# A change to a kernel

A Trainium2 kernel in Tile for eight cores. Each change is traced through the code before it is run; then its result is given, and at the end why.

## The inputs

From the reference program:

~~~python
kernel_name = 'mk_seq_postln_d1_jaxref_r8_e3c83c'
~~~

The reference program's inputs, by name, type and shape, before any split over the cores:

~~~text
L0_attn_hidden_states: bfloat16 [8, 512, 256]
L0_attn_W_qkvz: bfloat16 [256, 12288]
L0_attn_W_ba: bfloat16 [256, 64]
L0_attn_conv_weight: bfloat16 [8192, 4]
L0_attn_A_log: bfloat16 [32]
L0_attn_dt_bias: bfloat16 [32]
L0_attn_norm_weight: bfloat16 [128]
L0_attn_W_out: bfloat16 [4096, 256]
L0_ffn_W_up: bfloat16 [1024, 256]
L0_ffn_W_gate: bfloat16 [1024, 256]
L0_ffn_W_down: bfloat16 [256, 1024]
~~~

## The kernel

This version passes the check below.

~~~python
import concourse.bass as bass
import concourse.tile as tile
from concourse import mybir
BF = mybir.dt.bfloat16
F32 = mybir.dt.float32
ALU = mybir.AluOpType
AF = mybir.ActivationFunctionType
AX = mybir.AxisListType
NK, NV, D, S, C = 16, 32, 128, 512, 4
KHG = 2
NG = NK // KHG
HG = 2 * KHG
def input_shard_spec():
    return {"L0_attn_hidden_states": (("core_a", "core_b", "hbm"), None, None)}
def bc(ap, axis, n):
    a = ap.unsqueeze(axis)
    shp = list(a.shape)
    shp[axis] = n
    return a.to_broadcast(shp)
def kernel(tc, ins, outs):
    nc = tc.nc
    V, A, G, PE, SP = nc.vector, nc.scalar, nc.gpsimd, nc.tensor, nc.sync
    x_d = ins["L0_attn_hidden_states"]
    wq_d = ins["L0_attn_W_qkvz"]
    wba_d = ins["L0_attn_W_ba"]
    cw_d = ins["L0_attn_conv_weight"]
    al_d = ins["L0_attn_A_log"]
    dtb_d = ins["L0_attn_dt_bias"]
    nw_d = ins["L0_attn_norm_weight"]
    wo_d = ins["L0_attn_W_out"]
    wu_d, wg_d, wd_d = ins["L0_ffn_W_up"], ins["L0_ffn_W_gate"], ins["L0_ffn_W_down"]
    out = outs[0]
    from contextlib import ExitStack
    with ExitStack() as es:
        cst = es.enter_context(tc.tile_pool(name="cst", bufs=1))
        wrk = es.enter_context(tc.tile_pool(name="wrk", bufs=2))
        grp = es.enter_context(tc.tile_pool(name="grp", bufs=2))
        dr = es.enter_context(tc.tile_pool(name="dr", bufs=1, space=bass.MemoryType.DRAM))
        pp = es.enter_context(tc.tile_pool(name="pp", bufs=2, space=bass.MemoryType.PSUM))
        def ps(tag, dt=F32, n=512):
            if tag in "AB":
                tag = "F"
            return pp.tile([128, n], dt, tag=tag, name="ps" + tag, bufs={"F": 4, "I": 2, "S": 2}[tag])
        chain = [None]
        def ordered(i):
            if chain[0] is not None:
                tc.add_manual_dep(i.ins, chain[0].ins.name,
                                  mybir.DependencyInfo(mybir.DependencyClass.NoSync, mybir.DependencyReason.DATA),
                                  reason="act table order")
            chain[0] = i
            return i
        def after(i, j):
            if j is not None:
                tc.add_manual_dep(i.ins, j.ins.name,
                                  mybir.DependencyInfo(mybir.DependencyClass.NoSync, mybir.DependencyReason.DATA),
                                  reason="engine order")
            return i
        xtok = grp.tile([128, C, 256], BF, tag="og", name="xtok", bufs=3)
        SP.dma_start(xtok[:], x_d[0].rearrange("(c p) d -> p c d", p=128))
        wba = cst.tile([128, 2, 64], BF, name="wba")
        SP.dma_start(wba[:], wba_d.rearrange("(k p) n -> p k n", p=128))
        cwn = wrk.tile([64, 512], BF, tag="sq", name="cwn", bufs=4)
        SP.dma_start(cwn[:], cw_d.rearrange("(n p) j -> n (p j)", p=128))
        alog = cst.tile([32, 1], BF, name="alog")
        SP.dma_start(alog[:], al_d.rearrange("(h o) -> h o", o=1))
        dtb = cst.tile([32, 1], BF, name="dtb")
        SP.dma_start(dtb[:], dtb_d.rearrange("(h o) -> h o", o=1))
        nw = cst.tile([128, 1], BF, name="nw")
        SP.dma_start(nw[:], nw_d.rearrange("(h o) -> h o", o=1))
        wq_v = wq_d.rearrange("(k p) (h n) -> p k h n", p=128, h=NK)
        wo_v = wo_d.rearrange("(h p) n -> p h n", p=128)
        identf = cst.tile([128, 128], F32, name="identf")
        ident = cst.tile([128, 128], BF, name="ident")
        G.memset(identf[:], 1.0)
        G.affine_select(identf[:], identf[:], pattern=[[1, 128]], compare_op=ALU.is_equal,
                        fill=0.0, base=0, channel_multiplier=-1)
        V.tensor_copy(ident[:], identf[:])
        i32f = cst.tile([128, 32], F32, name="i32f")
        V.tensor_add(i32f[:], identf[:, 0:32], identf[:, 32:64])
        V.tensor_add(i32f[:], i32f[:], identf[:, 64:96])
        V.tensor_add(i32f[:], i32f[:], identf[:, 96:128])
        i32c = cst.tile([128, 32], BF, name="i32c")
        V.tensor_copy(i32c[:], i32f[:])
        eps6 = cst.tile([128, 1], F32, name="eps6")
        V.memset(eps6[:], 1e-6)
        eps5 = cst.tile([128, 1], F32, name="eps5")
        V.memset(eps5[:], 1e-5)
        onesf = cst.tile([128, 128], F32, name="onesf")
        V.memset(onesf[:], 1.0)
        one1 = cst.tile([128, 1], F32, name="one1")
        V.memset(one1[:], 1.0)
        selq = cst.tile([128, 2, HG], BF, name="selq")
        V.memset(selq[:], 0.0)
        for kl in range(KHG):
            V.memset(selq[:, kl, 2 * kl:2 * kl + 2], 1.0)
        onesb = cst.tile([128, 128], BF, name="onesb")
        V.memset(onesb[:], 1.0)
        sel1 = cst.tile([128, 16], BF, name="sel1")
        V.memset(sel1[:], 0.0)
        V.memset(sel1[:, 8:9], 1.0)
        msk = cst.tile([128, 5, 32], BF, name="msk")
        blk = cst.tile([128, 6, 32], F32, name="blk")
        for li in range(6):
            b = 1 << li
            nb = 128 // b
            full = wrk.tile([128, 128], F32, tag="mfull", name="mfull")
            V.memset(full[:], 1.0)
            G.affine_select(full[:], full[:], pattern=[[-b, nb], [0, b]], compare_op=ALU.is_ge,
                            fill=0.0, base=0, channel_multiplier=1)
            G.affine_select(full[:], full[:], pattern=[[b, nb], [0, b]], compare_op=ALU.is_ge,
                            fill=0.0, base=b - 1, channel_multiplier=-1)
            V.tensor_add(blk[:, li, :], full[:, 0:32], full[:, 32:64])
            V.tensor_add(blk[:, li, :], blk[:, li, :], full[:, 64:96])
            V.tensor_add(blk[:, li, :], blk[:, li, :], full[:, 96:128])
        lowf = wrk.tile([128, 128], F32, tag="mfull", name="lowf")
        V.memset(lowf[:], 1.0)
        G.affine_select(lowf[:], lowf[:], pattern=[[-1, 128]], compare_op=ALU.is_ge,
                        fill=0.0, base=-1, channel_multiplier=1)
        low = cst.tile([128, 32], F32, name="low")
        for q in range(4):
            V.tensor_copy(low[32 * q:32 * q + 32, :], lowf[32 * q:32 * q + 32, 32 * q:32 * q + 32])
        for li in range(5):
            m0 = wrk.tile([128, 32], F32, tag="m0", name="m0")
            V.tensor_sub(m0[:], blk[:, li + 1, :], blk[:, li, :])
            V.tensor_mul(m0[:], m0[:], low[:])
            V.tensor_sub(msk[:, li, :], i32f[:], m0[:])
        cmask = cst.tile([128, C, 128], BF, name="cmask")
        V.memset(cmask[:], 0.0)
        G.affine_select(cmask[:], cmask[:], pattern=[[0, C], [1, 128]], compare_op=ALU.is_ge,
                        fill=-1e30, base=0, channel_multiplier=-1)
        Ls, Rs = [], []
        for i in range(2):
            L = cst.tile([128, S], BF, name="L%d" % i)
            R = cst.tile([128, S], BF, name="R%d" % i)
            V.memset(L[:], 1.0)
            V.memset(R[:], 1.0)
            Ls.append(L)
            Rs.append(R)
        xT = cst.tile([128, 2, S], BF, name="xT")
        for k in range(2):
            p = ps("B", BF)
            for c in range(C):
                PE.transpose(p[:, 128 * c:128 * c + 128], xtok[:, c, 128 * k:128 * k + 128], ident[:])
            V.tensor_copy(xT[:, k, :], p[:])
        cw = cst.tile([128, 64, 4], F32, name="cw")
        p = ps("B", BF)
        for j in range(4):
            PE.transpose(p[:, 64 * j:64 * j + 64], cwn[:, j:512:4], ident[0:64, 0:64])
        V.tensor_copy(cw[:].rearrange("p n j -> p j n"), p[:, 0:256].rearrange("p (j n) -> p j n", j=4))
        def project(w):
            p = ps("A")
            for k in range(2):
                PE.matmul(p[:], lhsT=w[:, k, :], rhs=xT[:, k, :], start=(k == 0), stop=(k == 1))
            return p
        npre = [0]
        def pre_tile(p):
            pre = wrk.tile([128, S + 4], BF, tag="pre", name="pre", bufs=3)
            G.memset(pre[:, 0:3], 0.0)
            if True:
                A.activation(pre[:, 3:3 + S], p[:], AF.Copy)
            else:
                V.tensor_copy(pre[:, 3:3 + S], p[:])
            npre[0] += 1
            return pre
        def diags(n):
            dg = wrk.tile([128, 4, 128], BF, tag="dg", name="dg", bufs=3)
            G.affine_select(dg[:], bc(cw[:, n, :], 2, 128), pattern=[[0, 4], [1, 128]], compare_op=ALU.is_equal,
                            fill=0.0, base=0, channel_multiplier=-1)
            return dg
        nwf = cst.tile([128, 1], F32, name="nwf")
        V.tensor_copy(nwf[:], nw[:])
        dtbf = cst.tile([32, 1], F32, name="dtbf")
        negA = cst.tile([32, 1], F32, name="negA")
        wbr = cst.tile([128, 2, 2, NK, 2], BF, name="wbr")
        onesr = cst.tile([32, 128], F32, name="onesr")
        GLBh = cst.tile([128, NV, C], F32, name="GLBh")
        GLB = GLBh[:].rearrange("p h c -> p c h")
        sS = cst.tile([128, C, NV], F32, name="sS")
        ktS = cst.tile([128, C, NV], F32, name="ktS")
        gdec = cst.tile([128, C, NV], F32, name="gdec")
        gl_d = dr.tile([32, C], F32, name="gl_d")
        hml_d = dr.tile([NV, 2, 3, S], BF, name="hml_d")
        eq_d = dr.tile([NV, S], BF, name="eq_d")
        mark = {"qkvz": None}
        def gates():
            V.tensor_copy(dtbf[:], dtb[:])
            ordered(A.activation(negA[:], alog[:], AF.Exp))
            V.tensor_scalar(negA[:], negA[:], -1.0, None, ALU.mult)
            for w in range(2):
                V.tensor_copy(wbr[:, :, w, :, :],
                              wba[:].rearrange("p k (h w) -> p k h w", w=4)[:, :, :, 2 * w:2 * w + 2])
            wbf = wbr[:].rearrange("p k w h r -> p k w (h r)")
            pa, pb = ps("S"), ps("S")
            for w, p_ in ((1, pa), (0, pb)):
                for k in range(2):
                    PE.matmul(p_[0:32, :], lhsT=wbf[:, k, w, :], rhs=xT[:, k, :], start=(k == 0), stop=(k == 1))
            ez = [grp.tile([128, 2, S], F32, tag="PA", name="e%d" % i, bufs=3) for i in range(2)]
            ab = ez[0][0:32, :, :]
            sp = ez[1][0:32, :, :]
            qq = grp.tile([128, S], F32, tag="ktok", name="qq")
            Q = qq[0:64, :]
            Gc = Q[0:32, :]
            V.tensor_scalar(ab[:, 0, :], pa[0:32, :], dtbf[:], None, ALU.add)
            V.tensor_scalar(ab[:, 1, :], pb[0:32, :], -1.0, None, ALU.mult)
            ordered(A.activation(sp, ab, AF.Abs))
            ordered(A.activation(sp, sp, AF.Exp, scale=-1.0))
            ordered(A.activation(sp, sp, AF.Ln, bias=one1[0:32, :]))
            V.scalar_tensor_tensor(sp, ab, 0.0, sp, ALU.max, ALU.add)
            tcc = sp[:, 0, :]
            V.tensor_scalar(tcc, tcc, negA[:], None, ALU.mult)
            V.memset(onesr[:], 1.0)
            for c in range(C):
                V.tensor_tensor_scan(Gc[:, 128 * c:128 * c + 128], onesr[:], tcc[:, 128 * c:128 * c + 128],
                                     0.0, ALU.mult, ALU.add)
            SP.dma_start(gl_d[:], Gc.rearrange("h (c t) -> h c t", c=C)[:, :, 127])
            SP.dma_start(GLBh[:], gl_d[:].unsqueeze(0).to_broadcast([128, NV, C]))
            V.scalar_tensor_tensor(Q[32:64, :], Gc, -1.0, sp[:, 1, :], ALU.mult, ALU.subtract)
            hml = grp.tile([64, 3, S], BF, tag="og", name="hml", bufs=3)
            rem = wrk.tile([64, S], F32, tag="rl", name="rem", bufs=1)[:]
            V.tensor_copy(hml[:, 0, :], Q)
            V.tensor_sub(rem, Q, hml[:, 0, :])
            V.tensor_copy(hml[:, 1, :], rem)
            V.tensor_sub(rem, rem, hml[:, 1, :])
            mark["hml"] = V.tensor_copy(hml[:, 2, :], rem)
            for q in range(2):
                SP.dma_start(hml_d[:, q], hml[32 * q:32 * q + 32, :, :])
            return Q
        def gates_b(Q):
            Gc = Q[0:32, :]
            eqs = wrk.tile([32, S], BF, tag="sq", name="eqs", bufs=4)
            ordered(A.activation(eqs[:], Gc, AF.Exp))
            SP.dma_start(eq_d[:], eqs[:])
            QT = grp.tile([128, C, 64], F32, tag="og", name="QT", bufs=3)
            p = ps("A")
            for c in range(C):
                PE.transpose(p[:, 64 * c:64 * c + 64], Q[:, 128 * c:128 * c + 128], identf[0:64, 0:64])
            A.copy(QT[:], p[:, 0:256].rearrange("p (c t) -> p c t", c=C))
            ordered(A.activation(sS[:], QT[:, :, 0:32], AF.Exp))
            V.tensor_scalar(sS[:], sS[:], -1.0, None, ALU.mult)
            V.tensor_add(ktS[:], GLB, QT[:, :, 32:64])
            ordered(A.activation(ktS[:], ktS[:], AF.Exp))
            ordered(A.activation(gdec[:], GLB, AF.Exp))
        bigbd = cst.tile([128, 5, 16, 128], BF, name="bigbd")
        TTFs = [bigbd[:, 0 + i] for i in range(2)]
        PBDs = [bigbd[:, 2 + i] for i in range(2)]
        TBD = bigbd[:, 4]
        TA = cst.tile([64, 16, 64], BF, name="TA")
        st = [dict() for _ in range(NG)]
        def load_w(g):
            wqk = wrk.tile([128, 2, KHG, 768], BF, tag="wqk", name="wqk")
            for k in range(2):
                (A if g < 2 else SP).dma_start(wqk[:, k], wq_v[:, k, KHG * g:KHG * g + KHG, :])
            st[g]["w"] = wqk
        def stage_qkvz(g, qk=True, vz=True):
            d = st[g]
            wqk = d["w"]
            if qk:
                kq = grp.tile([128, KHG, C, 2, 128], BF, tag="kq", name="kq", bufs=3)
                d["kq"] = kq
            if vz:
                v = grp.tile([128, C, HG, 128], BF, tag="v", name="v", bufs=3)
                zs = grp.tile([128, HG, S], BF, tag="zs", name="zs", bufs=3)
                d["v"], d["zs"] = v, zs
            sqs = []
            units = []
            for w, (off, t0) in enumerate(((128, NK), (0, 0)) if qk else ()):
                for kl in range(KHG):
                    units.append(("qk", kl, w, wqk[:, :, kl, off:off + 128], t0 + KHG * g + kl))
            for hl in range(HG if vz else 0):
                kl, r = hl // 2, hl % 2
                units.append(("v", hl, 0, wqk[:, :, kl, 256 + 128 * r:384 + 128 * r],
                              2 * NK + 2 * (KHG * g + kl) + r))
                units.append(("z", hl, 0, wqk[:, :, kl, 512 + 128 * r:640 + 128 * r], None))
            def proj(u):
                p = project(u[3])
                if u[0] == "z":
                    return p, None
                return pre_tile(p), diags(u[4])
            def conv(u, pre, dg):
                kind, a, w = u[0], u[1], u[2]
                if kind == "z":
                    ordered(A.activation(zs[:, a, :], pre[:], AF.Silu))
                    return
                p2 = ps("B")
                if kind == "qk":
                    for j in range(4):
                        PE.matmul(p2[:], lhsT=dg[:, j, :], rhs=pre[:, j:j + S], start=(j == 0), stop=(j == 3))
                    ordered(A.activation(kq[:, a, :, w, :], p2[:].rearrange("p (c t) -> p c t", c=C), AF.Silu))
                    sq = wrk.tile([128, C, 128], BF, tag="qsq" if w else "ksq", name="sq", bufs=2)
                    mark["sq"] = G.tensor_tensor(sq[:], kq[:, a, :, w, :], kq[:, a, :, w, :], ALU.mult)
                    sqs.append(sq)
                    return
                for c in range(C):
                    for j in range(4):
                        mark["qkvz"] = PE.matmul(p2[:, 128 * c:128 * c + 128], lhsT=pre[:, 128 * c + j:128 * c + j + 128],
                                  rhs=dg[:, j, :], start=(j == 0), stop=(j == 3))
                ordered(A.activation(v[:, :, a, :], p2[:].rearrange("p (c d) -> p c d", c=C), AF.Silu))
            prev = None
            for i, u in enumerate(units):
                cur = (u,) + proj(u)
                if prev is not None:
                    conv(*prev)
                prev = cur
                yield
            conv(*prev)
            if qk:
                d["ksq"], d["qsq"] = sqs[0:KHG], sqs[KHG:]
        def stage_qe(g):
            pq = ps("A")
            for j in range(KHG):
                PE.matmul(pq[0:HG, :], lhsT=selq[:, j, :], rhs=st[g]["qsq"][j][:],
                          start=(j == 0), stop=(j == KHG - 1))
            qe = wrk.tile([HG, S], BF, tag="qe", name="qe", bufs=4)
            V.tensor_scalar(qe[:], pq[0:HG, :], 1.28e-4, 1.28e-10, ALU.mult, ALU.add)
            st[g]["qe"] = qe
        def stage_norm(g):
            d = st[g]
            RK = wrk.tile([128, KHG, S], BF, tag="RK", name="RK", bufs=1)
            for kl in range(KHG):
                p = ps("A")
                PE.matmul(p[:], lhsT=onesb[:], rhs=d["ksq"][kl][:], start=True, stop=True)
                lk = wrk.tile([128, S], F32, tag="lk", name="lk", bufs=1)
                ordered(A.activation(lk[:], p[:], AF.Ln, bias=eps6[:]))
                ordered(A.activation(RK[:, kl, :], lk[:], AF.Exp, scale=-0.5))
                kv = d["kq"][:, kl, :, 0, :]
                V.tensor_mul(kv, kv, RK[:, kl, :].rearrange("p (c t) -> p c t", c=C))
                yield
        def stage_prep(g):
            d = st[g]
            kq = d["kq"]
            hs = slice(HG * g, HG * g + HG)
            EQ = grp.tile([128, HG, S], BF, tag="EQ", name="EQ")
            d["EQ"] = EQ
            SP.dma_start(EQ[:], eq_d[hs, :].unsqueeze(0).to_broadcast([128, HG, S]))
            for k in range(KHG):
                for r in range(2):
                    eq = EQ[:, 2 * k + r, :].rearrange("p (c t) -> p c t", c=C)
                    G.tensor_tensor(eq, eq, kq[:, k, :, 1, :], ALU.mult)
            ktok = grp.tile([128, C, KHG, 128], BF, tag="ktok", name="ktok")
            d["ktok"] = ktok
            for k in range(KHG):
                pt = ps("B", BF)
                for c in range(C):
                    PE.transpose(pt[:, 128 * c:128 * c + 128], kq[:, k, c, 0, :], ident[:])
                A.activation(ktok[:, :, k, :], pt[:].rearrange("p (c d) -> p c d", c=C), AF.Copy)
                yield
        def stage_rows(g):
            L, R = Ls[g % 2], Rs[g % 2]
            for hl in range(HG):
                b0 = 32 * hl
                SP.dma_start(L[b0 + 3:b0 + 6, :], hml_d[HG * g + hl, 1])
                SP.dma_start(R[b0:b0 + 3, :], hml_d[HG * g + hl, 0])
        def stage_e(g):
            d = st[g]
            kq = d["kq"]
            L, R = Ls[g % 2], Rs[g % 2]
            PM = grp.tile([128, C, HG, 128], BF, tag="PM", name="PM")
            PA = grp.tile([128, C, HG, 128], BF, tag="PA", name="PA", bufs=3)
            d["PM"], d["PA"] = PM, PA
            Es = []
            for k in range(KHG):
                pes = [ps("A") for r in range(2)]
                for r in range(2):
                    PE.matmul(pes[r][:], lhsT=ident[:], rhs=cmask[:].rearrange("p c t -> p (c t)"),
                              start=True, stop=False)
                for c in range(C):
                    for r in range(2):
                        b0 = 32 * (2 * k + r)
                        cs = slice(128 * c, 128 * c + 128)
                        PE.matmul(pes[r][:, cs], lhsT=L[b0:b0 + 6, cs], rhs=R[b0:b0 + 6, cs],
                                  start=False, stop=(c == C - 1), tile_position=(b0, 0))
                for r in range(2):
                    Eb = wrk.tile([128, C, 128], BF, tag="Eb", name="Eb", bufs=4)
                    ordered(A.activation(Eb[:], pes[r][:].rearrange("p (c t) -> p c t", c=C), AF.Exp))
                    Es.append(Eb)
                yield
            PMu = PM[:].rearrange("p c h t -> p (c h) t")
            PBD = PBDs[g % 2]
            for cp in range(2):
                c2 = slice(2 * cp, 2 * cp + 2)
                for k in range(KHG):
                    pk = ps("B")
                    pkv = pk[:].rearrange("p (c m t) -> p c m t", c=2, m=2)
                    for ci in range(2):
                        c = 2 * cp + ci
                        PE.matmul(pk[:, 256 * ci:256 * ci + 256], lhsT=kq[:, k, c, 0, :],
                                  rhs=kq[:, k, c, :, :], start=True, stop=True)
                    for r in range(2):
                        hl = 2 * k + r
                        V.tensor_mul(PM[:, c2, hl, :], pkv[:, :, 0, :], Es[hl][:, c2, :])
                        mark["e"] = V.tensor_mul(PA[:, c2, hl, :], pkv[:, :, 1, :], Es[hl][:, c2, :])
                    yield
                us = slice(8 * cp, 8 * cp + 8)
                for q in range(4):
                    qs = slice(32 * q, 32 * q + 32)
                    G.affine_select(PBD[qs, us, qs], PMu[qs, us, qs], pattern=[[0, 8], [1, 32]],
                                    compare_op=ALU.not_equal, fill=1.0, base=0, channel_multiplier=-1)
        NU = 2 * HG
        def stage_inv(g, hf):
            d = st[g]
            us = slice(NU * hf, NU * hf + NU)
            PMu = d["PM"][:].rearrange("p c h t -> p (c h) t")[:, us]
            PBD, TTF, TB, TAh = PBDs[g % 2][:, us], TTFs[g % 2][:, us], TBD[:, us], TA[:, us]
            uv = lambda p_: p_.rearrange("p (u t) -> p u t", u=NU)
            T = None
            for li in range(5):
                pr = ps("I")
                for u in range(NU):
                    PE.matmul(pr[:, 32 * u:32 * u + 32], lhsT=PBD[:, u, :], rhs=(i32c[:] if T is None else T[:, u, :]),
                              start=True, stop=True)
                Rm = wrk.tile([128, NU, 32], BF, tag="Rm", name="Rm", bufs=4)
                V.tensor_mul(Rm[:], uv(pr[:, 0:256]), bc(msk[:, li, :], 1, NU))
                if T is None:
                    T = Rm
                else:
                    pt = ps("I")
                    for u in range(NU):
                        PE.matmul(pt[:, 32 * u:32 * u + 32], lhsT=TB[:, u, :], rhs=Rm[:, u, :], start=True, stop=True)
                    T = wrk.tile([128, NU, 32], BF, tag="T", name="T", bufs=4)
                    A.activation(T[:], uv(pt[:, 0:256]), AF.Copy)
                TT = wrk.tile([128, NU, 32], BF, tag="TT", name="TT", bufs=4)
                V.transpose(TT[:].rearrange("p u t -> p (u t)"), T[:].rearrange("p u t -> p (u t)"))
                dst = TB if li < 4 else TTF
                for q in range(4):
                    qs = slice(32 * q, 32 * q + 32)
                    V.tensor_copy(dst[qs, :, qs], TT[qs, :, :])
                yield
            pa2 = ps("I")
            for u in range(NU):
                for q in (0, 2):
                    PE.matmul(pa2[32 * q + 32:32 * q + 64, 32 * u:32 * u + 32],
                              lhsT=PMu[32 * q:32 * q + 32, u, 32 * q + 32:32 * q + 64],
                              rhs=T[32 * q:32 * q + 32, u, :], start=True, stop=True,
                              tile_position=(32 * q, 32 * q + 32))
            V.tensor_copy(TAh[0:32, :, 0:32], T[0:32, :, :])
            V.tensor_copy(TAh[32:64, :, 32:64], T[32:64, :, :])
            yield
            A2 = wrk.tile([128, NU, 32], BF, tag="A2", name="A2", bufs=2)
            for q in (1, 3):
                A.activation(A2[32 * q:32 * q + 32, :, :], uv(pa2[32 * q:32 * q + 32, 0:256]), AF.Copy, scale=-1.0)
            po = ps("I")
            for u in range(NU):
                for q in (0, 2):
                    q1 = slice(32 * q + 32, 32 * q + 64)
                    if q == 0:
                        PE.matmul(po[q1, 32 * u:32 * u + 32], lhsT=TT[q1, u, :], rhs=A2[q1, u, :],
                                  start=True, stop=True, tile_position=(32 * q + 32, 32 * q + 32))
                    PE.matmul(po[32 * q:32 * q + 32, 32 * u:32 * u + 32], lhsT=A2[q1, u, :], rhs=TT[q1, u, :],
                              start=True, stop=True, tile_position=(32 * q + 32, 32 * q))
            A.activation(TAh[32:64, :, 0:32], uv(po[32:64, 0:256]), AF.Copy)
            for q in (2, 0):
                A.activation(TTF[32 * q:32 * q + 32, :, 32 * q + 32:32 * q + 64], uv(po[32 * q:32 * q + 32, 0:256]), AF.Copy)
            yield
            A3 = wrk.tile([128, NU, 64], BF, tag="A3", name="A3", bufs=2)
            for u4 in range(0, NU, 8):
                p3 = ps("I")
                for u in range(8):
                    PE.matmul(p3[64:128, 64 * u:64 * u + 64], lhsT=PMu[0:64, u4 + u, 64:128],
                              rhs=TAh[0:64, u4 + u, :], start=True, stop=True, tile_position=(0, 64))
                A.activation(A3[64:128, u4:u4 + 8, :], p3[64:128, :].rearrange("p (u t) -> p u t", u=8),
                             AF.Copy, scale=-1.0)
            for u4 in range(0, NU, 8):
                p4 = ps("I")
                for u in range(8):
                    PE.matmul(p4[0:64, 64 * u:64 * u + 64], lhsT=A3[64:128, u4 + u, :],
                              rhs=TTF[64:128, u4 + u, 64:128], start=True, stop=True, tile_position=(64, 0))
                A.activation(TTF[0:64, u4:u4 + 8, 64:128], p4[0:64, :].rearrange("p (u t) -> p u t", u=8), AF.Copy)
        def stage_scan(g):
            d = st[g]
            kq, k0 = d["kq"], 0
            v, zs, EQ, ktok, PA, TTF = d["v"], d["zs"], d["EQ"], d["ktok"], d["PA"], TTFs[g % 2]
            og = grp.tile([128, HG, S], BF, tag="og", name="og", bufs=3)
            d["og"] = og
            hs = slice(HG * g, HG * g + HG)
            Sst = None
            h4 = lambda p_: p_[:].rearrange("p (h d) -> p h d", h=HG)
            for c in range(C):
                if c < C - 1:
                    kt = wrk.tile([128, KHG, 2, 128], BF, tag="kt", name="kt")
                    G.tensor_tensor(kt[:], bc(ktok[:, c, :, :], 2, 2),
                                    bc(ktS[:, c, hs].rearrange("p (k r) -> p k r", r=2), 3, 128), ALU.mult)
                    if Sst is not None:
                        Sd = wrk.tile([128, HG, 128], BF, tag="Sd", name="Sd")
                        G.tensor_tensor(Sd[:], Sst[:], bc(gdec[:, c, hs], 2, 128), ALU.mult)
                if Sst is not None:
                    U = wrk.tile([128, HG, 128], BF, tag="U", name="U")
                    pk2 = ps("S")
                    for k in range(KHG):
                        PE.matmul(pk2[:, 256 * k:256 * k + 256], lhsT=kq[:, k0 + k, c, 0, :],
                                  rhs=Sst[:, 2 * k:2 * k + 2, :], start=True, stop=True)
                    V.tensor_mul(U[:], h4(pk2), bc(sS[:, c, hs], 2, 128))
                    V.tensor_add(U[:], U[:], v[:, c, :, :])
                    Uu = U[:]
                else:
                    Uu = v[:, c, :, :]
                yield
                vn = wrk.tile([128, HG, 128], BF, tag="vn", name="vn")
                pv = ps("S")
                for hl in range(HG):
                    PE.matmul(pv[:, 128 * hl:128 * hl + 128], lhsT=TTF[:, c * HG + hl, :], rhs=Uu[:, hl, :],
                              start=True, stop=True)
                A.copy(vn[:], h4(pv))
                if c < C - 1:
                    Sn = wrk.tile([128, HG, 128], BF, tag="Sn", name="Sn")
                    p5 = ps("S")
                    for hl in range(HG):
                        PE.matmul(p5[:, 128 * hl:128 * hl + 128], lhsT=kt[:, hl // 2, hl % 2, :], rhs=vn[:, hl, :],
                                  start=True, stop=True)
                    if Sst is None:
                        A.activation(Sn[:], h4(p5), AF.Copy)
                    else:
                        V.tensor_add(Sn[:], h4(p5), Sd[:])
                p6 = ps("S")
                for hl in range(HG):
                    o6 = p6[:, 128 * hl:128 * hl + 128]
                    if Sst is not None:
                        PE.matmul(o6, lhsT=Sst[:, hl, :], rhs=EQ[:, hl, 128 * c:128 * c + 128], start=True, stop=False)
                    PE.matmul(o6, lhsT=vn[:, hl, :], rhs=PA[:, c, hl, :], start=(Sst is None), stop=True)
                V.tensor_mul(og[:, :, 128 * c:128 * c + 128], h4(p6), zs[:, :, 128 * c:128 * c + 128])
                if c < C - 1:
                    Sst = Sn
                yield
        def stage_out(g):
            og = st[g]["og"]
            hs = slice(HG * g, HG * g + HG)
            wo = wrk.tile([128, HG, 256], BF, tag="wo", name="wo", bufs=1)
            SP.dma_start(wo[:], wo_v[:, hs, :])
            pss = ps("A")
            for hl in range(HG):
                sq = wrk.tile([128, S], BF, tag="sq", name="sq", bufs=4)
                V.tensor_mul(sq[:], og[:, hl, :], og[:, hl, :])
                PE.matmul(pss[0:HG, :], lhsT=sel1[:, 8 - hl:8 - hl + HG], rhs=sq[:], start=(hl == 0), stop=(hl == HG - 1))
            rl = wrk.tile([HG, S], F32, tag="rl", name="rl", bufs=1)
            rli = V.scalar_tensor_tensor(rl[:], pss[0:HG, :], 1.0 / 128.0, st[g]["qe"][:], ALU.mult, ALU.add)
            after(V.tensor_scalar(wo[:], wo[:], nwf[:], None, ALU.mult), rli)
            ordered(A.activation(rl[:], rl[:], AF.Ln))
            rb_ = wrk.tile([HG, S], BF, tag="rb_", name="rb_", bufs=1)
            ordered(A.activation(rb_[:], rl[:], AF.Exp, scale=-0.5))
            r_d = dr.tile([HG, S], BF, tag="r_d", name="r_d", bufs=2)
            SP.dma_start(r_d[:], rb_[:])
            RB = grp.tile([128, HG, S], BF, tag="RB", name="RB", bufs=1)
            SP.dma_start(RB[:], r_d[:].unsqueeze(0).to_broadcast([128, HG, S]))
            st[g]["RB"], st[g]["wo"] = RB, wo
        def stage_out2(g):
            og, RB, wo = st[g]["og"], st[g]["RB"], st[g]["wo"]
            for hl in range(HG):
                V.tensor_mul(og[:, hl, :], og[:, hl, :], RB[:, hl, :])
            for t2 in range(2):
                py = ps("B")
                for t in range(2):
                    tk = 2 * t2 + t
                    for hl in range(HG):
                        after(PE.matmul(py[:, 256 * t:256 * t + 256], lhsT=og[:, hl, 128 * tk:128 * tk + 128],
                                        rhs=wo[:, hl, :], start=(hl == 0), stop=(hl == HG - 1)), mark["qkvz"])
                V.tensor_add(yacc[:, 2 * t2:2 * t2 + 2, :], yacc[:, 2 * t2:2 * t2 + 2, :],
                             py[:].rearrange("p (t d) -> p t d", t=2))
                yield
        def exp_set():
            ordered(A.preload_act_table_set("natural_log_exp_and_others"))
        def lag(gen, n):
            for _ in range(n):
                yield
            yield from gen
        def weave(*gens):
            gens = [[g, n, 0] for g, n in gens]
            while gens:
                x = min(gens, key=lambda t: (t[2] + 0.5) / t[1])
                x[2] += 1
                try:
                    next(x[0])
                except StopIteration:
                    gens.remove(x)
        def run(gen):
            for _ in gen:
                pass
        def fill(i):
            stage_qe(i)
            if i + 1 < NG:
                yield from stage_qkvz(i + 1)
            if i + 2 < NG:
                load_w(i + 2)
            if 3 <= i:
                yield from stage_out2(i - 3)
            yield from stage_prep(i)
            exp_set()
            if i + 1 < NG:
                stage_rows(i + 1)
                yield from stage_norm(i + 1)
                yield from stage_e(i + 1)
            if 2 <= i < NG - 1:
                stage_out(i - 2)
                yield
        wugT = cst.tile([128, 2, 2, 1024], BF, name="wugT")
        wuT, wgT = wugT[:, 0], wugT[:, 1]
        wdT = cst.tile([128, 8, 256], BF, name="wdT")
        fsc = cst.tile([128, 3], F32, name="fsc")
        sgd = cst.tile([128, 1], F32, name="sgd")
        def ffn_load():
            wun = grp.tile([128, 8, 256], BF, tag="og", name="wun", bufs=3)
            SP.dma_start(wun[:], wu_d.rearrange("(e p) d -> p e d", p=128))
            wgn = grp.tile([128, 8, 256], BF, tag="og", name="wgn", bufs=3)
            SP.dma_start(wgn[:], wg_d.rearrange("(e p) d -> p e d", p=128))
            wdn = grp.tile([128, 2, 1024], BF, tag="og", name="wdn", bufs=3)
            SP.dma_start(wdn[:], wd_d.rearrange("(k p) e -> p k e", p=128))
            return wun, wgn, wdn
        def ffn_prep(wun, wgn, wdn):
            pieces = [wun[:, 2 * j:2 * j + 2, :] for j in range(4)] + [wgn[:, 2 * j:2 * j + 2, :] for j in range(4)] + \
                     [wdn[:, :, 256 * j:256 * j + 256] for j in range(4)]
            asum = cst.tile([128, 12], F32, name="asum")
            for j, t in enumerate(pieces):
                V.tensor_reduce(asum[:, j:j + 1], t, axis=AX.XY, op=ALU.add, apply_absolute_value=True)
                yield
            p = ps("A")
            PE.matmul(p[:, 0:12], lhsT=onesf[:], rhs=asum[:], start=True, stop=True)
            ftot = cst.tile([128, 3], F32, name="ftot")
            V.tensor_reduce(ftot[:], p[:, 0:12].rearrange("p (m j) -> p m j", m=3), axis=AX.X, op=ALU.add)
            V.tensor_scalar(fsc[:], ftot[:], 1.0 / 262144.0, 1e-8, ALU.mult, ALU.add)
            fth = cst.tile([128, 3], F32, name="fth")
            fthn = cst.tile([128, 3], F32, name="fthn")
            V.tensor_scalar(fth[:], fsc[:], 0.5, None, ALU.mult)
            V.tensor_scalar(fthn[:], fsc[:], -0.5, None, ALU.mult)
            V.tensor_mul(sgd[:], fsc[:, 1:2], fsc[:, 2:3])
            yield
            for j, t in enumerate(pieces):
                m = j // 4
                pos = wrk.tile([128, 2, 256], BF, tag="sq", name="pos", bufs=4)
                V.tensor_scalar(pos[:], t, fth[:, m:m + 1], None, ALU.is_gt)
                V.tensor_scalar(t, t, fthn[:, m:m + 1], None, ALU.is_lt)
                V.tensor_sub(t, pos[:], t)
                p = ps("B", BF)
                for a in range(2):
                    for b in range(2):
                        src = t[:, b, 128 * a:128 * a + 128]
                        PE.transpose(p[:, 256 * a + 128 * b:256 * a + 128 * b + 128], src, ident[:])
                pv = p[:, 0:512].rearrange("p (a x) -> p a x", a=2)
                if m < 2:
                    A.activation((wuT, wgT)[m][:, :, 256 * (j % 4):256 * (j % 4) + 256], pv, AF.Copy)
                else:
                    A.activation(wdT[:, 2 * (j % 4):2 * (j % 4) + 2, :], pv, AF.Copy)
                yield
        yacc = cst.tile([128, C, 256], F32, name="yacc")
        V.tensor_copy(yacc[:], xtok[:])
        load_w(0)
        exp_set()
        gs = gates()
        V.memset(bigbd[:, 2], 0.0)
        run(stage_qkvz(0, vz=False))
        exp_set()
        stage_rows(0)
        gates_b(gs)
        run(stage_norm(0))
        run(stage_e(0))
        for i in (4, 3, 0, 1):
            after(G.memset(bigbd[:, i], 0.0), mark["sq"])
        G.memset(TA[:], 0.0)
        load_w(1)
        fw = ffn_load()
        run(stage_qkvz(0, qk=False))
        for i in range(NG):
            last = i == NG - 1
            parts = [(stage_inv(i, 0), 8), (lag(stage_inv(i, 1), 2 if last else 0), 10 if last else 8)]
            if i >= 1:
                parts.append((stage_scan(i - 1), 8))
            if i == 0:
                parts.append((ffn_prep(*fw), 26))
            parts.append((fill(i), 26 if not last else 5))
            weave(*parts)
        gl = NG - 1
        rsel = cst.tile([HG, HG, 128], BF, name="rsel")
        after(V.memset(rsel[:], 128.0), mark["hml"])
        G.affine_select(rsel[:], rsel[:], pattern=[[1, HG], [0, 128]], compare_op=ALU.is_equal,
                        fill=0.0, base=0, channel_multiplier=-1)
        def rms(p, sq, dst):
            lr = wrk.tile([128, S], F32, tag="lk", name="lr", bufs=1)
            ordered(A.activation(lr[:], p[:], AF.Ln, scale=1.0 / 128.0))
            ordered(A.activation(sq, lr[:], AF.Exp, scale=-0.5))
            V.tensor_mul(dst, dst, sq.rearrange("p (h t) -> p h t", h=dst.shape[1]) if len(dst.shape) == 3 else sq)
        def load_wo(g):
            wo = wrk.tile([128, HG, 256], BF, tag="wo", name="wo", bufs=1)
            SP.dma_start(wo[:], wo_v[:, HG * g:HG * g + HG, :])
            i = V.tensor_scalar(wo[:], wo[:], nwf[:], None, ALU.mult)
            return wo, i
        def out_direct(g):
            og = st[g]["og"]
            wo, wi = load_wo(g)
            for hl in range(HG):
                sq = wrk.tile([128, S], BF, tag="sq", name="sqd", bufs=4)
                A.activation(sq[:], og[:, hl, :], AF.Square)
                p = ps("A")
                PE.matmul(p[:], lhsT=onesb[:], rhs=sq[:], start=True, stop=False)
                PE.matmul(p[:], lhsT=rsel[:, hl, :], rhs=st[g]["qe"][:], start=False, stop=True)
                rms(p, sq[:], og[:, hl, :])
            for t2 in range(2):
                py = ps("B")
                for t in range(2):
                    tk = 2 * t2 + t
                    for hl in range(HG):
                        PE.matmul(py[:, 256 * t:256 * t + 256], lhsT=og[:, hl, 128 * tk:128 * tk + 128],
                                  rhs=wo[:, hl, :], start=(hl == 0), stop=(hl == HG - 1))
                V.tensor_add(yacc[:, 2 * t2:2 * t2 + 2, :], yacc[:, 2 * t2:2 * t2 + 2, :],
                             py[:].rearrange("p (t d) -> p t d", t=2))
        out_direct(gl - 2)
        run(stage_scan(gl))
        out_direct(gl - 1)
        wo7, _ = load_wo(gl)
        h1 = grp.tile([128, C, 256], F32, tag="v", name="h1", bufs=3)
        y2 = grp.tile([128, C, 256], F32, tag="v", name="y2", bufs=3)
        h1b = grp.tile([128, C, 256], BF, tag="PM", name="h1b")
        fin = grp.tile([128, C, 256], BF, tag="PM", name="fin")
        st6 = cst.tile([128, 2, C, 6], F32, name="st6")
        mv = cst.tile([128, 2, C, 2], F32, name="mv")
        rs = cst.tile([128, 2, C, 1], F32, name="rs")
        def out_chunk(c):
            og = st[gl]["og"]
            ogc = og[:, :, 128 * c:128 * c + 128]
            sq = wrk.tile([128, HG, 128], BF, tag="sq", name="sqc", bufs=4)
            V.tensor_mul(sq[:], ogc, ogc)
            p = ps("A")
            PE.matmul(p[:], lhsT=onesb[:], rhs=sq[:], start=True, stop=False)
            for hl in range(HG):
                PE.matmul(p[:, 128 * hl:128 * hl + 128], lhsT=rsel[:, hl, :],
                          rhs=st[gl]["qe"][:, 128 * c:128 * c + 128], start=False, stop=(hl == HG - 1))
            rms(p, sq[:].rearrange("p h t -> p (h t)"), ogc)
            py = ps("B")
            for hl in range(HG):
                PE.matmul(py[:, 0:256], lhsT=og[:, hl, 128 * c:128 * c + 128], rhs=wo7[:, hl, :],
                          start=(hl == 0), stop=(hl == HG - 1))
            V.tensor_add(yacc[:, c, :], yacc[:, c, :], py[:, 0:256])
        def layernorm(dst, src, which, hf):
            cs = slice(2 * hf, 2 * hf + 2)
            for c in range(2 * hf, 2 * hf + 2):
                V.bn_stats(st6[:, which, c, :], src[:, c, :])
                V.bn_aggr(mv[:, which, c, :], st6[:, which, c, :])
            ordered(A.activation(rs[:, which, cs], mv[:, which, cs, 1:2], AF.Ln, bias=eps5[:]))
            ordered(A.activation(rs[:, which, cs], rs[:, which, cs], AF.Exp, scale=-0.5))
            for c in range(2 * hf, 2 * hf + 2):
                V.tensor_scalar(dst[:, c, :], src[:, c, :], mv[:, which, c, 0:1], rs[:, which, c, :],
                                ALU.subtract, ALU.mult)
        def ffn(hf):
            cs = slice(2 * hf, 2 * hf + 2)
            V.tensor_copy(h1b[:, cs], h1[:, cs])
            p = ps("A", BF)
            for k in range(2):
                for c in range(2):
                    PE.transpose(p[:, 256 * k + 128 * c:256 * k + 128 * c + 128],
                                 h1b[:, 2 * hf + c, 128 * k:128 * k + 128], ident[:])
            hT = wrk.tile([128, 2, 256], BF, tag="sq", name="hT", bufs=4)
            V.tensor_copy(hT[:], p[:].rearrange("p (k t) -> p k t", k=2))
            hid = grp.tile([128, 8, 256], BF, tag="zs", name="hid", bufs=3)
            for e2 in range(4):
                pu, pg = ps("A"), ps("B")
                for p_, w_ in ((pu, wuT), (pg, wgT)):
                    for e in range(2):
                        for k in range(2):
                            PE.matmul(p_[:, 256 * e:256 * e + 256],
                                      lhsT=w_[:, k, 256 * e2 + 128 * e:256 * e2 + 128 * e + 128],
                                      rhs=hT[:, k, :], start=(k == 0), stop=(k == 1))
                su = wrk.tile([128, S], BF, tag="sq", name="su", bufs=4)
                ordered(A.activation(su[:], pu[:], AF.Silu, scale=fsc[:, 0:1]))
                V.tensor_mul(hid[:, 2 * e2:2 * e2 + 2, :].rearrange("p e t -> p (e t)"), pg[:], su[:])
            py = ps("S")
            for t in range(2):
                for e in range(8):
                    PE.matmul(py[:, 256 * t:256 * t + 256], lhsT=hid[:, e, 128 * t:128 * t + 128],
                              rhs=wdT[:, e, :], start=(e == 0), stop=(e == 7))
            V.scalar_tensor_tensor(y2[:, cs].rearrange("p t d -> p (t d)"), py[:], sgd[:],
                                   h1[:, cs].rearrange("p t d -> p (t d)"), ALU.mult, ALU.add)
        def gather(hf):
            cs = slice(2 * hf, 2 * hf + 2)
            every = bigbd[:, 2 - 2 * hf:4 - 2 * hf].rearrange("p a u t -> p (a u t)").rearrange("p (r f) -> p r f", r=8)
            with tc.collective(replica_groups=[list(range(8))], shared_outs=[every], sems=1) as cc:
                (recv,) = cc.sems
                cc.remote_dma_broadcast_einops(every, fin[:, cs].rearrange("p c d -> p (c d)"), remote_sem=recv,
                                               repeat="R p f -> S p R f")
                cc.wait_inc(recv, 16, acquire=[every])
            for r in range(8):
                eng = SP if r % 2 == 0 else A
                eng.dma_start(out[r].rearrange("(c p) d -> p c d", p=128)[:, cs, :],
                              every[:, r, :].rearrange("p (c d) -> p c d", c=2))
        out_chunk(0)
        out_chunk(1)
        layernorm(h1, yacc, 0, 0)
        ffn(0)
        exp_set()
        out_chunk(2)
        out_chunk(3)
        layernorm(fin, y2, 1, 0)
        layernorm(h1, yacc, 0, 1)
        gather(0)
        ffn(1)
        exp_set()
        layernorm(fin, y2, 1, 1)
        gather(1)
~~~

## The check

Each version is built for the chip and then run in the instruction-level simulator with its race detector on. The run must end, and the outputs must be finite and agree with the reference within bounds. A version can fail by a data race, a semaphore race, a deadlock, NaN or inf, wrong values, a read of memory that it has not written, or a refusal by the build. The simulator fills memory that was never written with NaN and refuses most reads of bytes that still belong to an earlier tile. Tile gives a tile its slot at its first write; tiles of one tag take their slots in the order in which the code first writes them, while other ready work may be reordered; a deadlock over slots is found when the kernel is built. The race detector takes semaphore waits and drains, with what follows from them, as order. Queue order serves between TensorE's matmuls and transposes, except in the row-tile case below; on another engine it does not order a compute instruction's write after an earlier compute instruction's read, whatever the distance. It also counts as data races, when nothing orders them, two engines on one PSUM bank and 32-partition quadrant, reads included; two matmuls from different row tiles of one tiling mode into one bank and quadrant; and two Pool instructions in which different Q7 cores both read or both write the same 16 partitions, the cores being counted from each operand's start partition. A wait on an engine's compute instruction covers its earlier compute instructions. Most reads of SBUF or PSUM bytes last written under another tensor's name are refused, padding included.

## Change 1, to the kernel above

~~~diff
--- before.py
+++ after.py
@@ -570,6 +570,10 @@
                     next(x[0])
                 except StopIteration:
                     gens.remove(x)
+        def scan_steps(gen, n):
+            for _ in range(n):
+                next(gen)
+                yield
         def run(gen):
             for _ in gen:
                 pass
@@ -583,6 +587,8 @@
                 yield from stage_out2(i - 3)
             yield from stage_prep(i)
             exp_set()
+            if i == NG - 1:
+                yield from out_direct(i - 2)
             if i + 1 < NG:
                 stage_rows(i + 1)
                 yield from stage_norm(i + 1)
@@ -656,15 +662,7 @@
         load_w(1)
         fw = ffn_load()
         run(stage_qkvz(0, qk=False))
-        for i in range(NG):
-            last = i == NG - 1
-            parts = [(stage_inv(i, 0), 8), (lag(stage_inv(i, 1), 2 if last else 0), 10 if last else 8)]
-            if i >= 1:
-                parts.append((stage_scan(i - 1), 8))
-            if i == 0:
-                parts.append((ffn_prep(*fw), 26))
-            parts.append((fill(i), 26 if not last else 5))
-            weave(*parts)
+        tl = {}
         gl = NG - 1
         rsel = cst.tile([HG, HG, 128], BF, name="rsel")
         after(V.memset(rsel[:], 128.0), mark["hml"])
@@ -690,6 +688,7 @@
                 PE.matmul(p[:], lhsT=onesb[:], rhs=sq[:], start=True, stop=False)
                 PE.matmul(p[:], lhsT=rsel[:, hl, :], rhs=st[g]["qe"][:], start=False, stop=True)
                 rms(p, sq[:], og[:, hl, :])
+                yield
             for t2 in range(2):
                 py = ps("B")
                 for t in range(2):
@@ -699,14 +698,7 @@
                                   rhs=wo[:, hl, :], start=(hl == 0), stop=(hl == HG - 1))
                 V.tensor_add(yacc[:, 2 * t2:2 * t2 + 2, :], yacc[:, 2 * t2:2 * t2 + 2, :],
                              py[:].rearrange("p (t d) -> p t d", t=2))
-        out_direct(gl - 2)
-        run(stage_scan(gl))
-        out_direct(gl - 1)
-        wo7, _ = load_wo(gl)
-        h1 = grp.tile([128, C, 256], F32, tag="v", name="h1", bufs=3)
-        y2 = grp.tile([128, C, 256], F32, tag="v", name="y2", bufs=3)
-        h1b = grp.tile([128, C, 256], BF, tag="PM", name="h1b")
-        fin = grp.tile([128, C, 256], BF, tag="PM", name="fin")
+                yield
         st6 = cst.tile([128, 2, C, 6], F32, name="st6")
         mv = cst.tile([128, 2, C, 2], F32, name="mv")
         rs = cst.tile([128, 2, C, 1], F32, name="rs")
@@ -723,7 +715,7 @@
             rms(p, sq[:].rearrange("p h t -> p (h t)"), ogc)
             py = ps("B")
             for hl in range(HG):
-                PE.matmul(py[:, 0:256], lhsT=og[:, hl, 128 * c:128 * c + 128], rhs=wo7[:, hl, :],
+                PE.matmul(py[:, 0:256], lhsT=og[:, hl, 128 * c:128 * c + 128], rhs=tl['wo7'][:, hl, :],
                           start=(hl == 0), stop=(hl == HG - 1))
             V.tensor_add(yacc[:, c, :], yacc[:, c, :], py[:, 0:256])
         def layernorm(dst, src, which, hf):
@@ -731,19 +723,18 @@
             for c in range(2 * hf, 2 * hf + 2):
                 V.bn_stats(st6[:, which, c, :], src[:, c, :])
                 V.bn_aggr(mv[:, which, c, :], st6[:, which, c, :])
-            ordered(A.activation(rs[:, which, cs], mv[:, which, cs, 1:2], AF.Ln, bias=eps5[:]))
-            ordered(A.activation(rs[:, which, cs], rs[:, which, cs], AF.Exp, scale=-0.5))
+            G.tensor_scalar(rs[:, which, cs], mv[:, which, cs, 1:2], 1e-5, -0.5, ALU.add, ALU.pow)
             for c in range(2 * hf, 2 * hf + 2):
                 V.tensor_scalar(dst[:, c, :], src[:, c, :], mv[:, which, c, 0:1], rs[:, which, c, :],
                                 ALU.subtract, ALU.mult)
         def ffn(hf):
             cs = slice(2 * hf, 2 * hf + 2)
-            V.tensor_copy(h1b[:, cs], h1[:, cs])
+            V.tensor_copy(tl['h1b'][:, cs], tl['h1'][:, cs])
             p = ps("A", BF)
             for k in range(2):
                 for c in range(2):
                     PE.transpose(p[:, 256 * k + 128 * c:256 * k + 128 * c + 128],
-                                 h1b[:, 2 * hf + c, 128 * k:128 * k + 128], ident[:])
+                                 tl['h1b'][:, 2 * hf + c, 128 * k:128 * k + 128], ident[:])
             hT = wrk.tile([128, 2, 256], BF, tag="sq", name="hT", bufs=4)
             V.tensor_copy(hT[:], p[:].rearrange("p (k t) -> p k t", k=2))
             hid = grp.tile([128, 8, 256], BF, tag="zs", name="hid", bufs=3)
@@ -758,36 +749,50 @@
                 su = wrk.tile([128, S], BF, tag="sq", name="su", bufs=4)
                 ordered(A.activation(su[:], pu[:], AF.Silu, scale=fsc[:, 0:1]))
                 V.tensor_mul(hid[:, 2 * e2:2 * e2 + 2, :].rearrange("p e t -> p (e t)"), pg[:], su[:])
+                yield
             py = ps("S")
             for t in range(2):
                 for e in range(8):
                     PE.matmul(py[:, 256 * t:256 * t + 256], lhsT=hid[:, e, 128 * t:128 * t + 128],
                               rhs=wdT[:, e, :], start=(e == 0), stop=(e == 7))
-            V.scalar_tensor_tensor(y2[:, cs].rearrange("p t d -> p (t d)"), py[:], sgd[:],
-                                   h1[:, cs].rearrange("p t d -> p (t d)"), ALU.mult, ALU.add)
+            V.scalar_tensor_tensor(tl['y2'][:, cs].rearrange("p t d -> p (t d)"), py[:], sgd[:],
+                                   tl['h1'][:, cs].rearrange("p t d -> p (t d)"), ALU.mult, ALU.add)
         def gather(hf):
             cs = slice(2 * hf, 2 * hf + 2)
             every = bigbd[:, 2 - 2 * hf:4 - 2 * hf].rearrange("p a u t -> p (a u t)").rearrange("p (r f) -> p r f", r=8)
             with tc.collective(replica_groups=[list(range(8))], shared_outs=[every], sems=1) as cc:
                 (recv,) = cc.sems
-                cc.remote_dma_broadcast_einops(every, fin[:, cs].rearrange("p c d -> p (c d)"), remote_sem=recv,
+                cc.remote_dma_broadcast_einops(every, tl['fin'][:, cs].rearrange("p c d -> p (c d)"), remote_sem=recv,
                                                repeat="R p f -> S p R f")
                 cc.wait_inc(recv, 16, acquire=[every])
             for r in range(8):
                 eng = SP if r % 2 == 0 else A
                 eng.dma_start(out[r].rearrange("(c p) d -> p c d", p=128)[:, cs, :],
                               every[:, r, :].rearrange("p (c d) -> p c d", c=2))
+        for i in range(NG):
+            last = i == NG - 1
+            parts = [(stage_inv(i, 0), 8), (lag(stage_inv(i, 1), 2 if last else 0), 10 if last else 8)]
+            if i >= 1:
+                parts.append((stage_scan(i - 1), 8))
+            if i == 0:
+                parts.append((ffn_prep(*fw), 26))
+            parts.append((fill(i), 26 if not last else 11))
+            weave(*parts)
+        scan = stage_scan(gl)
+        weave((out_direct(gl - 1), 6), (scan_steps(scan, 4), 4))
+        tl["wo7"], _ = load_wo(gl)
+        for n, (b, t) in dict(h1=("v", F32), y2=("v", F32), h1b=("PM", BF), fin=("PM", BF)).items():
+            tl[n] = grp.tile([128, C, 256], t, tag=b, name=n, bufs=3 if b == "v" else 2)
         out_chunk(0)
         out_chunk(1)
-        layernorm(h1, yacc, 0, 0)
-        ffn(0)
+        layernorm(tl["h1"], yacc, 0, 0)
+        weave((ffn(0), 5), (scan, 4))
         exp_set()
         out_chunk(2)
         out_chunk(3)
-        layernorm(fin, y2, 1, 0)
-        layernorm(h1, yacc, 0, 1)
+        layernorm(tl["h1"], yacc, 0, 1)
+        layernorm(tl["fin"], tl["y2"], 1, 0)
         gather(0)
-        ffn(1)
-        exp_set()
-        layernorm(fin, y2, 1, 1)
+        run(ffn(1))
+        layernorm(tl["fin"], tl["y2"], 1, 1)
         gather(1)
~~~

### Trace

1. The hunks, in order.
 - `scan_steps(gen, n)` is new: it advances a generator n times, yielding after each.
 - `fill`: at i = 7, `out_direct(5)` now runs inside the weave (tags wo, sq, F, lk; `yacc`).
 - The main loop moves below the tail helpers; `tl = {}` appears, and `rsel` is now built before the loop.
 - `out_direct` becomes a generator with 4 + 2 yields.
 - `wo7`, `h1`, `y2`, `h1b`, `fin` become `tl` entries of the same tags wo, v and PM.
 - `layernorm`: two activations become one `G.tensor_scalar` with add and pow on `rs`.
 - `ffn` becomes a generator with 4 yields.
 - Tail: scan 7 is split, with four steps woven with `out_direct(6)` and the rest with `ffn(0)`. The two layernorms after chunk 3 swap, and the last `exp_set` goes.

2. Python names and generators. `fill` calls `out_direct`, a closure name bound before the loop executes. `out_direct` is only used through `yield from` or `weave`, `ffn` only through `weave` or `run`. `scan_steps` calls `next(gen)` four times. `stage_scan` yields twice for each of c = 0..3, so eight times, and no StopIteration escapes. The five `tl` keys are set before `out_chunk(0)`. No helper body runs earlier with a missing key.

3. Does `out_chunk` read written og? After four scan steps, c = 0 and c = 1 have passed their second yield. The `V.tensor_mul(og[:, :, 128 * c:...], h4(p6), ...)` line precedes that yield, so columns 0..255 of og7 are written. `out_chunk(0)` and `(1)` read exactly columns 0..127 and 128..255. The second weave drains the generator: a weave removes a member only on StopIteration, so c = 2 and 3 are written before `out_chunk(2)`. `out_chunk` rescales og in place; does the resumed scan reread those columns? Its state is `Sst`, not og, so the values stay right.

4. Tag og, 3 slots. At i = 7, og4, og5 and og6 are live: `stage_out2(4)` reads og4 and `out_direct(5)` reads og5. og7 is first written in the following weave, after both have been emitted; it can take og4's slot. `out_direct(6)` runs beside it on og6. Three live tiles at most, so no slot cycle here.

5. Tag wo, 1 slot. `stage_out(4)` is called in `fill(6)`, and its wo is last read in `stage_out2(4)`, which precedes `out_direct(5)` within `fill(7)`. Then come wo of group 5, wo of group 6, and `tl["wo7"]` after the weave. Each first write comes in code order after the previous tile's last reader. Tag qe has 4 slots: qe7 takes qe3's, whose last read was in `stage_out(3)` at i = 5. qe5, qe6 and qe7 survive to their use.

6. Could tags v, zs and PM cycle now that scan 7 is unfinished when the tail tiles are written? v holds v5, v6, v7. `h1` takes v5's slot (scan 5 ended at i = 6), `y2` v6's (scan 6 ended at i = 7), and v7 remains for c = 2, 3. zs holds zs5, zs6, zs7: `hid` of `ffn(0)` takes zs5's and that of `ffn(1)` zs6's, so zs7 is untouched. PM holds PM6 and PM7; both were last read by `stage_inv`, finished with the loop. `h1` is 4·256·4 = 4096 bytes against v's 4·4·128·2 = 4096, so slot sizes do not change. Nothing waits on a tile that a later write releases.

7. PSUM through the new weaves. Tag S has 2 slots. In scan, pk2 is read before the first yield, and pv, p5 and p6 before the second, so no S tile is held across a yield. `ffn`'s `py = ps("S")` is written and read after its last yield in one segment. Tag F (4 slots): `pu` and `pg` are consumed before the new yield, and `out_direct`'s p and py likewise. stage_inv keeps to tag I. Each tile has whole banks, so no two live tiles share a bank, and within one tile dependencies are tracked.

8. sq, 4 slots. `hT` lives across the yields of `ffn(0)`, while scan's tiles are kt, Sd, U, vn and Sn, not sq. Each `su` is consumed in its own step. In the i = 7 weave only `out_direct(5)` uses sq. lk has 1 slot and is used by `rms` alone there, since stage_norm does not run at i = 7.

9. `rsel` earlier. `mark["hml"]` is set in `gates()`, which ran before, so the edge runs forward from an existing Vector instruction to another. The memset covers all of [4, 4, 128] and the Pool select reads written data. The matmul in `out_direct(5)` uses `rsel[:, hl, :]` and `qe` on the same four partitions. Contents are as before.

10. The new Pool instruction. `mv[:, which, cs, 1:2]` is [128, 2, 1] fp32 and `rs[:, which, cs]` is [128, 2, 1] fp32, both SBUF, so the rule against PSUM on GpSimd is met. It computes (var + 1e-5)^-0.5, equal to exp(-0.5·ln(var + eps)); var ≥ 0 gives a positive base, so no NaN. Whether pow is taken on this engine: the Trainium skill does not say, and no printed line refuses it. `bn_aggr` on Vector precedes and the Vector `tensor_scalar` follows; Tile emits those waits. Each rs slice is written once, from partition 0, so among these rs writes different Q7 cores share no partitions.

11. Activation tables. In `fill(7)`, `exp_set()` precedes `out_direct(5)`, whose Ln and Exp are in the `ordered` chain. The second weave mixes Silu with scan's Copy; the Trainium skill's ScalarE page lists copy as filler in every set. `exp_set()` follows before `out_chunk(2)`. After `ffn(1)` only Pool and Vector work on rs remains, so the dropped `exp_set` has no user.

12. Layernorm swap: h1 half 1 reads yacc chunks 2, 3, finished by `out_chunk(2)` and `(3)`. fin half 0 reads y2 half 0, written at the end of `ffn(0)`. Slices of mv and rs differ by `which` and c.

13. Does a gather overwrite live state? `gather(0)` receives in `bigbd[:, 2:4]`, the PBDs, last read in inversion 7. `gather(1)` receives in `bigbd[:, 0:2]`, and scan 7 reads TTFs[1]; that scan is drained by the weave before either gather is emitted. `shared_outs=[every]` and `acquire=[every]` are unchanged.

14. Weighing: no slot cycle, unwritten read or lost wait has appeared. The riskiest new access is `out_chunk(0)` on a half-finished og7, closed by the og write standing before the fourth yield. What remains open is the legality of pow on Pool, a build refusal if it fails. The forecast is a pass.

Verdict before the run: it passes the check (chance of passing: 84 in 100).

### Result

The version was refused by the build.

~~~text
AssertionError: tensor_scalar on nc.gpsimd: op0=add and op1=pow must each be one of bypass, add, subtract, mult, max, min, is_equal, is_gt, is_ge, is_le, is_lt, the Pool engine's TENSOR_SCALAR op set (neuron-cc: NCC_IXCG966 "Instruction engine check failed (Pool)"; a bit-vector op pair is a Vector-engine-only form there, NCC_IBIR766). not_equal and the bit-vector ops run on nc.vector.tensor_scalar; divide, pow, mod and abs_max on neither engine's tensor_scalar
~~~

## Trying a fix

The build refuses op1=pow in a gpsimd tensor_scalar; op0=add is on the printed list, pow is not. The only such call is layernorm's new `G.tensor_scalar(rs[:, which, cs], mv[:, which, cs, 1:2], 1e-5, -0.5, ALU.add, ALU.pow)`. Step 10 left this legality open. Moving the line to Vector would not help, since the message puts pow on neither engine's tensor_scalar. A repair must supply (var + 1e-5)^-0.5 with accepted instructions. Scalar Ln with `bias=eps5[:]`, then Exp with scale -0.5, is the form used before, and eps5 is still filled. The change dropped the last `exp_set()` because no Exp followed `ffn(1)`; now Ln and Exp follow its Silu again, so that line returns too. No other printed call uses pow.

~~~diff
--- before.py
+++ after.py
@@ -724,5 +724,6 @@
                 V.bn_stats(st6[:, which, c, :], src[:, c, :])
                 V.bn_aggr(mv[:, which, c, :], st6[:, which, c, :])
-            G.tensor_scalar(rs[:, which, cs], mv[:, which, cs, 1:2], 1e-5, -0.5, ALU.add, ALU.pow)
+            ordered(A.activation(rs[:, which, cs], mv[:, which, cs, 1:2], AF.Ln, bias=eps5[:]))
+            ordered(A.activation(rs[:, which, cs], rs[:, which, cs], AF.Exp, scale=-0.5))
             for c in range(2 * hf, 2 * hf + 2):
                 V.tensor_scalar(dst[:, c, :], src[:, c, :], mv[:, which, c, 0:1], rs[:, which, c, :],
@@ -795,4 +796,5 @@
         gather(0)
         run(ffn(1))
+        exp_set()
         layernorm(tl["fin"], tl["y2"], 1, 1)
         gather(1)
~~~

The refused operation is gone, and both activations are ones that the passing kernel used on the same slices. Every layernorm follows a preload of the Ln and Exp set, and the ordered chain runs in code order, so it closes no cycle. The weaves, the early `out_direct(5)` and the split scan stay. The build stopped before they were simulated, so a slot or race fault there could have been hidden; the tag counts for og, sq, v, zs, PM and S show none, which favours a pass. Chance of passing: 88 in 100.

The patched version passed the check.

The pass confirms that the two Scalar activations replace the refused Pool line and that the early `out_direct(5)`, the weaves and the split scan hold in the simulator; the patched version was not run on a chip. The patch cures the fault. It gives up the move of the inverse square root to Pool and the dropped `exp_set()`. That restored `exp_set()` was not tested alone, so its need is not proven.

## Why change 1 failed

The deciding rule comes from the message: each of the two ops of a Pool `tensor_scalar` must be in the listed set, and one allowed op does not carry the other. Before the change, these lines were safe because the power was never an ALU op: `layernorm` computed it with `AF.Ln` and `AF.Exp` on the Scalar engine, and no Pool `tensor_scalar` was issued.

On a chip. The build refuses this version, so no program exists and nothing reaches a chip.

The trace in hindsight. Step 10 visited the right line and failed to decide it. It noted that "no printed line refuses it", then went on to waits and Q7 cores; step 14 named the legality of pow as open and still forecast a pass. A missing rule was treated as permission. The printed code gave a warning, though no proof: the kernel before the change has no `ALU.pow` on any engine and no `G.tensor_scalar` at all, and computes every inverse square root by the `AF.Ln` and `AF.Exp` pair. The compute forms that it issues on Pool are `memset`, `affine_select` and `tensor_tensor` with `ALU.mult`. Step 14 also ranked the half-finished `og7` as the riskiest new access, although the new engine and op pair was an instruction form without a precedent in the kernel. The conclusions of steps 3 to 9, 12 and 13 on slots, slices and order agree with the patched version, which keeps that restructuring and passes.

To carry over. When a change moves arithmetic to Pool's `tensor_scalar`, check each of the two ops against that engine's op set: pow is refused there, and by the message on Vector's `tensor_scalar` too. In this case an accepted form was the Scalar engine's Ln with the epsilon as bias, followed by Exp with scale -0.5.
